# A change to a kernel

A Trainium2 kernel in Tile for eight cores. Each change is traced through the code before it is run; then its result is given, and at the end why.

## The inputs

From the reference program:

~~~python
kernel_name = 'mk_seq_postln_d1_jaxref_r8_d86d16'
_drawn_inputs = setup_float32
def setup_float32(seed: int=0):
    np.random.seed(seed)
    _w = jnp.asarray
    def _L0_attn_setup():
        import jax, jax.numpy as jnp
        import numpy as np
        B, S, D_IN, D_H = (8, 512, 128, 128)
        def _uniform(k, shape, bound):
            return jax.random.uniform(k, shape, jnp.float32, -bound, bound)
        def log_g(v):
            return jnp.where(v >= 0, jnp.log(jnp.where(v >= 0, v + 0.5, 1.0)), -jax.nn.softplus(-v))
        key = jax.random.key(0)
        ks = jax.random.split(key, 5)
        stdv = 1.0 / np.sqrt(D_IN)
        x = jax.random.normal(ks[0], (B, S, D_IN), jnp.float32)
        Wz = _uniform(ks[1], (D_H, D_IN), stdv)
        bz = _uniform(ks[2], (D_H,), stdv)
        Wh = _uniform(ks[3], (D_H, D_IN), stdv)
        bh = _uniform(ks[4], (D_H,), stdv)
        return {'x': x, 'Wz': Wz, 'bz': bz, 'Wh': Wh, 'bh': bh}
    _L0_attn_in = _L0_attn_setup()
    def _L0_ffn_setup():
        import jax, jax.numpy as jnp
        import numpy as np
        B, T, E, C, H, G = (2, 256, 8, 128, 256, 16)
        key = jax.random.key(0)
        ks = jax.random.split(key, 7)
        return {'hidden_states': jax.random.normal(ks[0], (B, T, C), jnp.float32), 'w_red': jax.random.normal(ks[1], (C, G), jnp.float32) * 0.02, 'wg': jax.random.normal(ks[2], (E, G), jnp.float32), 'W1': jax.random.normal(ks[3], (E, C, H), jnp.float32) * 0.02, 'b1': jax.random.normal(ks[4], (E, H), jnp.float32) * 0.02, 'W2': jax.random.normal(ks[5], (E, H, C), jnp.float32) * 0.02, 'b2': jax.random.normal(ks[6], (E, C), jnp.float32) * 0.02}
    _L0_ffn_in = _L0_ffn_setup()
    _d = {'L0_attn_x': _L0_attn_in['x'], 'L0_attn_Wz': _L0_attn_in['Wz'], 'L0_attn_bz': _L0_attn_in['bz'], 'L0_attn_Wh': _L0_attn_in['Wh'], 'L0_attn_bh': _L0_attn_in['bh'], 'L0_ffn_w_red': _L0_ffn_in['w_red'], 'L0_ffn_wg': _L0_ffn_in['wg'], 'L0_ffn_W1': _L0_ffn_in['W1'], 'L0_ffn_b1': _L0_ffn_in['b1'], 'L0_ffn_W2': _L0_ffn_in['W2'], 'L0_ffn_b2': _L0_ffn_in['b2']}
    _x0 = _d['L0_attn_x']
    _d['L0_attn_x'] = jax.random.normal(jax.random.fold_in(jax.random.key(0), 1), (8, 512, 128), dtype=_x0.dtype)
    del _x0
    return _d
def setup_float32(seed=0):
    import zlib
    import numpy as np
    out = dict(_drawn_inputs(seed))
    spreads = {}
    factors = {'L0_attn_bz': 8.0,
     'L0_ffn_w_red': 8.0,
     'L0_ffn_wg': 8.0,
     'L0_ffn_W1': 8.0,
     'L0_ffn_b1': 8.0,
     'L0_ffn_W2': 8.0,
     'L0_ffn_b2': 8.0}
    for name, (base, spread) in spreads.items():
        noise = np.random.default_rng([zlib.crc32(name.encode()), seed]).standard_normal(out[name].shape)
        drawn = base * np.exp(spread * noise) if base else spread * noise
        out[name] = jnp.asarray(drawn.astype(out[name].dtype))
    for name, factor in factors.items():
        out[name] = (out[name] * factor).astype(out[name].dtype)
    return out
def setup_inputs():
    return {k: jnp.asarray(v).astype(jnp.bfloat16) for k, v in setup_float32(0).items()}
~~~

## The kernel

This version passes the check below. Lines that stand in the diff are not repeated here, as marked.

~~~python
# ... lines 1 to 4 stand in the diff
ALU = mybir.AluOpType
ACTF = mybir.ActivationFunctionType
AX = mybir.AxisListType
EPS = 1e-5
BIG = 1e30
def input_shard_spec():
    return {"L0_attn_x": (("core_a", "core_b", "hbm"), None, None)}
def kernel(tc, ins, outs):
    nc = tc.nc
    V, A, G, P = nc.vector, nc.scalar, nc.gpsimd, nc.tensor
    x = ins["L0_attn_x"]
    Wz, bz, Wh, bh = (ins["L0_attn_" + k] for k in ("Wz", "bz", "Wh", "bh"))
    w_red, wg, W1, b1, W2, b2 = (
        ins["L0_ffn_" + k] for k in ("w_red", "wg", "W1", "b1", "W2", "b2")
    )
    out = outs[0]
    with (
        tc.sbuf_pool(name="sb", bufs=1) as sb,
        tc.psum_pool(name="ps", bufs=1) as ps,
        tc.manual_schedule(),
    ):
        dums = {}
# ... lines 27 to 34 stand in the diff
        wgs = sb.tile([8, 16], BF16, name="wgs")
        w1 = sb.tile([128, 8, 128, 2], BF16, name="w1")
# ... lines 37 to 48 stand in the diff
            return t
        def diag(src, fill, name):
            t = sb.tile([128, 128], BF16, name=name)
            G.affine_select(out=t[:], in_=src[:], compare_op=ALU.is_equal, fill=fill, base=0,
                            pattern=[[-1, 128]], channel_multiplier=1)
# ... lines 54 to 60 stand in the diff
        G.dma_start(out=bias[:, 1:2], in_=bh[:].rearrange("(p o) -> p o", o=1))
        mhalf = const(G, [128, 2], F32, -0.5, "mhalf")
        identf = sb.tile([8, 8], F32, name="identf")
        V.tensor_copy(identf[:], ident[0:8, 0:8])
# ... lines 65 to 71 stand in the diff
        for o in (0, 4):
            G.affine_select(out=nb[:], in_=nb[:], compare_op=ALU.not_equal, fill=0.0, base=-o,
                            pattern=[[-1, 4]], channel_multiplier=1)
        b2a = const(V, [128, 2, 128], BF16, 0.0, "b2a")
# ... lines 76 to 81 stand in the diff
        load(b2a[32:40], b2[:, None, :].to_broadcast([8, 2, 128]))
        load(
# ... lines 84 to 98 stand in the diff
            if tag not in dums:
                ndum[0] += 1
                pd = bank(tag, [128, 512], F32, f"pd{ndum[0]}")
                dums[tag] = pd
# ... lines 103 to 356 stand in the diff
            G.iota(iota40[:, o : o + 8], pattern=[[1, 8]], base=0, channel_multiplier=0,
# ... lines 358 to 422 stand in the diff
~~~

## The check

Each version is built for the chip and then run in the instruction-level simulator with its race detector on. The run must end, and the outputs must be finite and agree with the reference within bounds. A version can fail by a data race, a semaphore race, a deadlock, NaN or inf, wrong values, a read of memory that it has not written, or a refusal by the build. The simulator fills memory that was never written with NaN and refuses most reads of bytes that still belong to an earlier tile. Tile gives a tile its slot at its first write; tiles of one tag take their slots in the order in which the code first writes them, while other ready work may be reordered; a deadlock over slots is found when the kernel is built.

## Change 1, to the kernel above

~~~diff
--- before.py
+++ after.py
@@ -1,4 +1,9 @@
 from concourse import mybir
+from concourse.libnrt import (
+    PhysicalAddress,
+    get_dma_mask_from_physical,
+    logical_to_physical_core_id,
+)
 F32 = mybir.dt.float32
 BF16 = mybir.dt.bfloat16
 U32 = mybir.dt.uint32
@@ -27,8 +32,7 @@
         def bank(tag, shape, dt, name):
             dums.pop(tag, None)
             return ps.tile(shape, dt, name=name, tag=tag, bufs=1)
-        xin = sb.tile([128, 2, 2, 128], BF16, name="xin")
-        xr = x[0, :, :].rearrange("(h p j) c -> h p j c", h=2, j=2)
+        xin = sb.tile([128, 4, 128], BF16, name="xin")
         wzh = sb.tile([128, 2, 128], BF16, name="wzh")
         bias = sb.tile([128, 2], BF16, name="bias")
         wred = sb.tile([128, 16], BF16, name="wred")
@@ -37,12 +41,12 @@
         w2 = sb.tile([128, 8, 2, 128], BF16, name="w2")
         def load(o, i):
             nc.sync.dma_start(out=o, in_=i)
-        load(xin[:, 0], xr[0])
+        load(xin[:, 0], x[0, 0:128, :])
         load(wzh[:, 1], Wh[:, :])
         load(wzh[:, 0], Wz[:, :])
+        load(xin[:, 1:4], x[0, 128:512, :].rearrange("(t p) c -> p t c", p=128))
+        load(bias[:, 0:1], bz[:].rearrange("(p o) -> p o", o=1))
         load(wred[:], w_red[:, :])
-        load(bias[:, 0:1], bz[:].rearrange("(p o) -> p o", o=1))
-        load(xin[:, 1], xr[1])
         def const(eng, shape, dt, val, name):
             t = sb.tile(shape, dt, name=name)
             eng.memset(t[:], val)
@@ -54,7 +58,7 @@
             return t
         warm = const(V, [128, 1], F32, 0.0, "warm")
         dz = const(V, [128, 512], BF16, 0.0, "dz")
-        A.activation(warm[:], warm[:], ACTF.Sigmoid)
+        A.activation(warm[:], warm[:], ACTF.Gelu)
         one = const(G, [128, 128], BF16, 1.0, "one")
         ident = diag(one, 0.0, "ident")
         G.dma_start(out=wgs[:], in_=wg[:, :])
@@ -65,7 +69,8 @@
         cb = sb.tile([128, 128], BF16, name="cb")
         V.tensor_scalar(cb[:], ident[:], -1.0 / 128, None, ALU.add)
         cf = sb.tile([128, 136], F32, name="cf")
-        V.tensor_copy(cf[:, 0:128], cb[:])
+        V.tensor_scalar(cf[:, 0:128], cb[:], 0.25, None, ALU.mult)
+        wrx = sb.tile([128, 8], F32, name="wrx")
         big = const(V, [8, 16], F32, 1e4, "big")
         b1a = const(V, [128, 4, 128, 2], BF16, 0.0, "b1a")
         nb = const(G, [8, 4], F32, -BIG, "nb")
@@ -76,6 +81,7 @@
         four = const(V, [128, 128], BF16, 4.0, "four")
         onehot = const(V, [128, 4, 128], BF16, 0.0, "onehot")
         epsb = const(V, [128, 1], F32, (EPS / 128.0) ** 0.5, "epsb")
+        half = const(V, [128, 1], F32, 0.5, "half")
         iota40 = sb.tile([128, 40], F32, name="iota40")
         load(w1[:].rearrange("c e q k -> c e (q k)"), W1[:, :, :].rearrange("e c h -> c e h"))
         load(b1a[32:40].rearrange("e p q k -> e p (q k)"), b1[:, None, :].to_broadcast([8, 4, 256]))
@@ -84,15 +90,18 @@
             w2[:].rearrange("q e k c -> q e (k c)"),
             W2[:, :, :].rearrange("e (q k) c -> q e (k c)", k=2),
         )
-        xT = sb.tile([128, 2, 128, 2], BF16, name="xT")
-        xTf = sb.tile([128, 2, 128, 2], F32, name="xTf")
-        H = sb.tile([128, 2, 128, 2], F32, name="H")
-        bsc = sb.tile([128, 4], F32, name="bsc")
+        xT = sb.tile([128, 512], BF16, name="xT")
+        xTf = sb.tile([128, 512], F32, name="xTf")
+        H = sb.tile([128, 512], F32, name="H")
+        CH = (slice(0, 128), slice(128, 384), slice(384, 512))
+        def ts(t):
+            return slice(128 * t, 128 * t + 128)
+        bsc = sb.tile([128, 3], F32, name="bsc")
         wT = sb.tile([128, 2, 128], BF16, name="wT")
-        gate = [{}, {}]
+        gate = [{}, {}, {}]
         ndum = [0]
         def copy(eng, o, i):
-            (A.copy if eng is A else V.tensor_copy)(o, i)
+            (A.copy if eng is A else eng.tensor_copy)(o, i)
         def dummy(tag, n, cols=128):
             if n == 0:
                 return
@@ -103,254 +112,211 @@
             pd = dums[tag]
             for _ in range(n):
                 P.matmul(pd[:, 0:cols], lhsT=dz[:, 0:128], rhs=dz[:, 0:cols], start=True, stop=True)
-        def xpose(h):
-            px = bank(f"b{h}", [128, 2, 128], BF16, f"px{h}")
-            for j in range(2):
-                P.transpose(px[:, j], xin[:, h, j], ident[:])
-            copy((V, A)[h], xT[:, h], px[:].rearrange("d j p -> d p j"))
-        def proj(h, which=((1, "p"), (0, "z"))):
-            rhs = xT[:, h].rearrange("d p j -> d (p j)")
-            for i, name in which:
-                tag = ("c0", "c1", "b2", "b3")[2 * h + 1 - i]
-                kp = bank(tag, [128, 256], F32, f"kp{h}{name}")
-                gate[h][name] = kp
-                P.matmul(kp[:], lhsT=wT[:, i], rhs=rhs, start=True, stop=True)
-        def gates_act(h):
-            kp, kz = gate[h]["p"], gate[h]["z"]
-            for n in ("sg", "zs", "a", "g", "b"):
-                gate[h][n] = sb.tile([128, 256], F32, name=f"{n}{h}")
-            A.activation(gate[h]["sg"][:], kp[:], ACTF.Sigmoid, bias=bsc[:, 1:2])
-            A.activation(gate[h]["zs"][:], kz[:], ACTF.Sigmoid, bias=bsc[:, 0:1])
-            A.activation(gate[h]["a"][:], kz[:], ACTF.Sigmoid, bias=bsc[:, 2:3], scale=-1.0)
-        def gates_dve(h, i):
-            g = gate[h]
-            if i == 0:
-                V.scalar_tensor_tensor(g["g"][:], g["p"][:], bsc[:, 3:4], g["sg"][:], ALU.add, ALU.max)
+        def xpose(lo, hi, tag):
+            px = bank(tag, [128, hi - lo, 128], BF16, f"px{lo}")
+            for t in range(lo, hi):
+                P.transpose(px[:, t - lo], xin[:, t], ident[:])
+            return px
+        def proj(c, i, name, dst):
+            gate[c][name] = dst
+            P.matmul(dst, lhsT=wT[:, i], rhs=xT[:, CH[c]], start=True, stop=True)
+        def gt(c, n):
+            if n not in gate[c]:
+                w = CH[c].stop - CH[c].start
+                gate[c][n] = sb.tile([128, w], F32, name=f"{n}{c}")[:]
+            return gate[c][n]
+        def g_th(c):
+            A.activation(gt(c, "th"), gate[c]["p"], ACTF.Tanh, bias=bsc[:, 1:2], scale=0.25)
+        def g_tz(c):
+            A.activation(gt(c, "tz"), gate[c]["z"], ACTF.Tanh, bias=bsc[:, 0:1], scale=0.5)
+        def g_a(c):
+            A.activation(gt(c, "a"), gate[c]["tz"], ACTF.Identity, bias=half[:], scale=-0.5)
+        def g_u(c):
+            V.scalar_tensor_tensor(gt(c, "u"), gate[c]["p"], bsc[:, 2:3], gate[c]["th"], ALU.add, ALU.max)
+        def g_tp(c, eng):
+            eng.tensor_scalar(gt(c, "tp"), gate[c]["tz"], 1.0, None, ALU.add)
+        def g_b(c):
+            V.scalar_tensor_tensor(gt(c, "b"), gate[c]["u"], 1.0, gate[c]["tp"], ALU.add, ALU.mult)
+        def scan(c):
+            o = CH[c].start
+            V.tensor_tensor_scan(
+                H[:, CH[c]], gate[c]["a"], gate[c]["b"], H[:, o - 1 : o] if o else 2.0, ALU.mult, ALU.add
+            )
+        land = nc.dram_tensor("land", [8, 512, 128], BF16)
+        S = {}
+        def buf(name, shape, dt=F32):
+            return sb.tile(shape, dt, name=name)
+        lga = buf("lga", [128, 4, 8])
+        mxa = buf("mxa", [128, 4, 8])
+        ixa = buf("ixa", [128, 4, 8], U32)
+        ssqa = buf("ssqa", [128, 4])
+        rstda = buf("rstda", [128, 4])
+        wa = buf("wa", [128, 4, 2])
+        junk = buf("junk", [128, 2, 128])
+        x1a = buf("x1a", [128, 4, 128], BF16)
+        Da = buf("Da", [128, 4, 2, 128], BF16)
+        oha = buf("oha", [128, 512], BF16)
+        xma = [buf(f"xm{c}", [128, 2, CH[c].stop - CH[c].start], BF16) for c in range(3)]
+        gha = [buf(f"gh{c}", [128, 8, CH[c].stop - CH[c].start], BF16) for c in range(3)]
+        za = buf("za", [128, 4, 128])
+        sta = buf("sta", [128, 4, 6])
+        mva = buf("mva", [128, 4, 2])
+        r2a = buf("r2a", [128, 4])
+        ota = [buf(f"ot{t}", [128, 128], BF16) for t in range(4)]
+        def chunk(t):
+            c = (0, 1, 1, 2)[t]
+            o = 128 * t - CH[c].start
+            return c, slice(o, o + 128)
+        def yc(t, tag):
+            S["psy", t] = bank(tag, [128, 136], F32, f"psy{t}")
+            P.matmul(S["psy", t][:, 0:128], lhsT=xT[:, ts(t)], rhs=cb[:], start=True, stop=False)
+        def yr(t):
+            P.matmul(S["psy", t][:, 128:136], lhsT=xTf[:, ts(t)], rhs=wrx[:], start=False, stop=False)
+        def yh(t):
+            P.matmul(S["psy", t][:], lhsT=H[:, ts(t)], rhs=cf[:], start=False, stop=True)
+        def logits(t):
+            V.tensor_copy(lga[:, t], S["psy", t][:, 128:136])
+        def square(t):
+            A.activation(junk[:, t % 2], S["psy", t][:, 0:128], ACTF.Square, scale=128.0 ** -0.5,
+                         bias=epsb[:], accum_out=ssqa[:, t : t + 1])
+        def rstd(lo, hi):
+            G.tensor_tensor(rstda[:, lo:hi], ssqa[:, lo:hi], mhalf[:, 0 : hi - lo], ALU.pow)
+        def argmax(tt):
+            for t in tt:
+                V.max(mxa[:, t], lga[:, t])
+            for t in tt:
+                V.max_index(ixa[:, t], mxa[:, t], lga[:, t])
+        def mask(t, s, eng):
+            if s == 0:
+                eng.tensor_scalar(Da[:, t, 0], ident4[:], ixa[:, t, 0:1], None, ALU.is_gt)
             else:
-                V.tensor_tensor(g["b"][:], g["g"][:], g["zs"][:], ALU.mult)
-        def scan(h):
-            init = 0.5 if h == 0 else H[:, 0, 127, 1:2]
-            V.tensor_tensor_scan(
-                H[:, h].rearrange("d p j -> d (p j)"), gate[h]["a"][:], gate[h]["b"][:],
-                init, ALU.mult, ALU.add,
-            )
-        every = [sb.tile([128, 8, 256], BF16, name=f"every{h}") for h in range(2)]
-        ots = [sb.tile([128, 256], BF16, name=f"ot{h}") for h in range(2)]
-        S = [{}, {}]
-        def T(h, name, shape, dt=F32):
-            t = sb.tile(shape, dt, name=f"{name}_{h}")
-            S[h][name] = t
-            return t
-        def yc(h, j):
-            if h == 0:
-                S[h]["psy", j] = bank(("b0", "c2")[j], [128, 136], F32, f"psy0{j}")[:]
+                eng.tensor_scalar(Da[:, t, 1], identb[:], ixa[:, t, 0:1], None, ALU.is_le)
+        def hot(t, eng):
+            eng.tensor_scalar(onehot[:, t, 0:40], iota40[:], ixa[:, t, 0:1], None, ALU.is_equal)
+        def ohT(lo, hi, tag, eng):
+            pso = bank(tag, [128, hi - lo, 128], F32, f"pso{lo}")
+            for t in range(lo, hi):
+                P.matmul(pso[:, t - lo], lhsT=onehot[:, t], rhs=ident[:], start=True, stop=True)
+            copy(eng, oha[:, 128 * lo : 128 * hi], pso[:].rearrange("e j t -> e (j t)"))
+        def x1mul(t, eng):
+            o, i, r = x1a[:, t], S["psy", t][:, 0:128], rstda[:, t : t + 1]
+            if eng is A:
+                A.activation(o, i, ACTF.Copy, scale=r)
             else:
-                if j == 0:
-                    S[h]["t"] = bank("b1", [128, 2, 136], F32, "psy1")
-                S[h]["psy", j] = S[h]["t"][:, j]
-            P.matmul(S[h]["psy", j][:, 0:128], lhsT=xT[:, h, :, j], rhs=cb[:], start=True, stop=False)
-        def yr(h, j):
-            P.matmul(S[h]["psy", j][:, 128:136], lhsT=xTf[:, h, :, j], rhs=cf[:, 128:136],
-                     start=False, stop=False)
-        def yh(h, j):
-            P.matmul(S[h]["psy", j], lhsT=H[:, h, :, j], rhs=cf[:], start=False, stop=True)
-        def logits(h):
-            lg = T(h, "lg", [128, 2, 8])
-            for j in range(2):
-                V.tensor_copy(lg[:, j], S[h]["psy", j][:, 128:136])
-        def squares(h):
-            psy = [S[h]["psy", j] for j in range(2)]
-            ssq = T(h, "ssq", [128, 2])
-            junk = T(h, "junk", [128, 2, 128])
-            rstd = T(h, "rstd", [128, 2])
-            if h == 0:
-                for j in range(2):
-                    A.activation(junk[:, j], psy[j][:, 0:128], ACTF.Square, scale=128.0 ** -0.5,
-                                 bias=epsb[:], accum_out=ssq[:, j : j + 1])
-                    G.tensor_tensor(rstd[:, j : j + 1], ssq[:, j : j + 1], mhalf[:, 0:1], ALU.pow)
-            else:
-                bst = T(h, "bst", [128, 2, 6])
-                bmv = T(h, "bmv", [128, 2, 2])
-                for j in range(2):
-                    V.bn_stats(bst[:, j], psy[j][:, 0:128])
-                for j in range(2):
-                    V.bn_aggr(bmv[:, j], bst[:, j])
-                V.tensor_scalar(ssq[:], bmv[:, :, 1], EPS, None, ALU.add)
-                G.tensor_tensor(rstd[:], ssq[:], mhalf[:], ALU.pow)
-        def argmax(h):
-            lg = S[h]["lg"]
-            mx = T(h, "mx", [128, 2, 8])
-            ix = T(h, "ix", [128, 2, 8], U32)
-            for j in range(2):
-                V.max(mx[:, j], lg[:, j])
-            for j in range(2):
-                V.max_index(ix[:, j], mx[:, j], lg[:, j])
-        def masks(h):
-            ix = S[h]["ix"]
-            D = T(h, "D", [128, 2, 2, 128], BF16)
-            for j in range(2):
-                V.tensor_scalar(D[:, j, 0], ident4[:], ix[:, j, 0:1], None, ALU.is_gt)
-                V.tensor_scalar(D[:, j, 1], identb[:], ix[:, j, 0:1], None, ALU.is_le)
-        def hot(h, eng):
-            ix = S[h]["ix"]
-            for j in range(2):
-                eng.tensor_scalar(onehot[:, 2 * h + j, 0:40], iota40[:], ix[:, j, 0:1], None, ALU.is_equal)
-        def ohT(h, eng):
-            pso = bank(("c3", "b2")[h], [128, 2, 128], F32, f"pso{h}")
-            oh = T(h, "oh", [128, 256], BF16)
-            for j in range(2):
-                P.matmul(pso[:, j], lhsT=onehot[:, 2 * h + j], rhs=ident[:], start=True, stop=True)
-            copy(eng, oh[:], pso[:].rearrange("e j t -> e (j t)"))
-        def x1mul(h):
-            psy, rstd = [S[h]["psy", j] for j in range(2)], S[h]["rstd"]
-            x1 = T(h, "x1", [128, 2, 128], BF16)
-            for j in range(2):
-                if h == 0:
-                    A.activation(x1[:, j], psy[j][:, 0:128], ACTF.Copy, scale=rstd[:, j : j + 1])
-                else:
-                    V.tensor_scalar(x1[:, j], psy[j][:, 0:128], rstd[:, j : j + 1], None, ALU.mult)
-        def xmask_pe(h, j):
-            x1, D = S[h]["x1"], S[h]["D"]
-            if j == 0:
-                T(h, "xm", [128, 2, 256], BF16)
-                if h == 0:
-                    S[h]["px"] = [bank(t, [128, 2, 128], F32, f"psx{t}")[:] for t in ("b2", "b3")]
-                else:
-                    t = bank("b3", [128, 2, 2, 128], F32, "psx1")
-                    S[h]["px"] = [t[:, 0], t[:, 1]]
-            P.matmul(S[h]["px"][j], lhsT=x1[:, j], rhs=D[:, j].rearrange("t s u -> t (s u)"),
+                V.tensor_scalar(o, i, r, None, ALU.mult)
+        def xmask_pe(t, tag):
+            S["px", t] = bank(tag, [128, 2, 128], F32, f"psx{t}")
+            P.matmul(S["px", t][:], lhsT=x1a[:, t], rhs=Da[:, t].rearrange("t s u -> t (s u)"),
                      start=True, stop=True)
-        def xmask_out(h, j, eng):
-            copy(eng, S[h]["xm"][:, :, j * 128 : (j + 1) * 128], S[h]["px"][j])
-        def score_a(h):
-            lg, rstd, mx = (S[h][k] for k in ("lg", "rstd", "mx"))
-            nh = T(h, "nh", [128, 2])
-            bi = T(h, "bi", [128, 2])
-            th = T(h, "th", [128, 2, 8])
-            G.tensor_scalar(nh[:], rstd[:], -0.5, None, ALU.mult)
-            G.tensor_tensor(bi[:], mx[:, :, 0], nh[:], ALU.mult)
-            G.tensor_scalar(bi[:], bi[:], -1.0, None, ALU.mult)
-            for j in range(2):
-                A.activation(th[:, j], lg[:, j], ACTF.Tanh,
-                             bias=bi[:, j : j + 1], scale=nh[:, j : j + 1])
-        def score_b(h):
-            th, ix = S[h]["th"], S[h]["ix"]
-            sr = T(h, "sr", [128, 2])
-            m = T(h, "m", [128, 2, 2])
-            w = T(h, "w", [128, 2, 2])
-            V.tensor_scalar(th[:], th[:], 1.0, None, ALU.add)
-            V.tensor_scalar(m[:, :, 0], ix[:, :, 0], 4.0, None, ALU.is_lt)
-            V.reciprocal(th[:], th[:])
-            V.tensor_scalar(m[:, :, 1], ix[:, :, 0], 4.0, None, ALU.is_ge)
-            V.tensor_reduce(sr[:], th[:], AX.X, ALU.add)
-            V.tensor_scalar(sr[:], sr[:], 2.0, -8.0, ALU.mult, ALU.add)
-            V.reciprocal(sr[:], sr[:])
-            V.tensor_tensor(w[:], m[:], sr[:, :, None].to_broadcast([128, 2, 2]), ALU.mult)
-        def l1(h, p):
-            oh, xm = S[h]["oh"], S[h]["xm"]
-            gh = S[h].get("gh") or T(h, "gh", [128, 8, 256], BF16)
-            p1 = bank(f"c{p}", [128, 2, 256], F32, f"p1_{h}{p}")
+        def xmask_out(t, eng):
+            c, sl = chunk(t)
+            copy(eng, xma[c][:, :, sl], S["px", t][:])
+        th = buf("th", [128, 4, 8])
+        sr = buf("sr", [128, 4])
+        msel = buf("msel", [128, 4, 2])
+        def score_a(lo, hi):
+            n, r = hi - lo, slice(lo, hi)
+            G.tensor_tensor(th[:, r], mxa[:, r, 0:1].to_broadcast([128, n, 8]), lga[:, r], ALU.subtract)
+            G.tensor_tensor(th[:, r], th[:, r], rstda[:, r, None].to_broadcast([128, n, 8]), ALU.mult)
+            A.activation(th[:, r], th[:, r], ACTF.Tanh, scale=0.5)
+        def score_b(lo, hi):
+            n, r = hi - lo, slice(lo, hi)
+            V.tensor_scalar(th[:, r], th[:, r], 1.0, None, ALU.add)
+            V.tensor_scalar(msel[:, r, 0], ixa[:, r, 0], 4.0, None, ALU.is_lt)
+            V.reciprocal(th[:, r], th[:, r])
+            V.tensor_scalar(msel[:, r, 1], ixa[:, r, 0], 4.0, None, ALU.is_ge)
+            V.tensor_reduce(sr[:, r], th[:, r], AX.X, ALU.add)
+            V.tensor_scalar(sr[:, r], sr[:, r], 2.0, -8.0, ALU.mult, ALU.add)
+            V.reciprocal(sr[:, r], sr[:, r])
+            V.tensor_tensor(wa[:, r], msel[:, r], sr[:, r, None].to_broadcast([128, n, 2]), ALU.mult)
+        def l1(c, p):
+            xm, n = xma[c], CH[c].stop - CH[c].start
+            p1 = bank(("c0 c1 c2 c0", "c1 c2 c0 c3", "c1 c2 c0 c3")[c].split()[p], [128, 2, n], F32, f"p1_{c}{p}")
             for k in range(2):
                 P.matmul(p1[:, k], lhsT=w1[:, p, :, k], rhs=xm[:, 0], start=True, stop=False)
                 P.matmul(p1[:, k], lhsT=w1[:, 4 + p, :, k], rhs=xm[:, 1], start=False, stop=False)
-                P.matmul(p1[:, k], lhsT=b1a[:, p, :, k], rhs=oh[:], start=False, stop=True)
-            A.activation(gh[:, 2 * p : 2 * p + 2], p1[:], ACTF.Gelu)
-        def l2(h, j, lo, hi):
-            oh, gh = S[h]["oh"], S[h]["gh"]
-            js = slice(j * 128, (j + 1) * 128)
+                P.matmul(p1[:, k], lhsT=b1a[:, p, :, k], rhs=oha[:, CH[c]], start=False, stop=True)
+            A.activation(gha[c][:, 2 * p : 2 * p + 2], p1[:], ACTF.Gelu)
+        def l2(t, tag, lo=0, hi=8):
+            c, sl = chunk(t)
             if lo == 0:
-                p2 = bank(f"b{h + 2 * j}", [128, 2, 128], F32, f"p2_{h}{j}")
-                S[h]["p2", j] = p2
-                P.matmul(p2[:], lhsT=oh[:, js], rhs=b2a[:], start=True, stop=False)
-            p2 = S[h]["p2", j]
+                S["p2", t] = bank(tag, [128, 2, 128], F32, f"p2_{t}")
+                P.matmul(S["p2", t][:], lhsT=oha[:, ts(t)], rhs=b2a[:], start=True, stop=False)
             for i in range(lo, hi):
                 p, k = i // 2, i % 2
-                P.matmul(p2[:], lhsT=gh[:, i, js], rhs=w2[:, p::4, k, :], start=False, stop=(i == 7))
-        def ln2_z(h, j, s):
-            w, x1 = S[h]["w"], S[h]["x1"]
-            z, p2 = S[h].get("z") or T(h, "z", [128, 2, 128]), S[h]["p2", j]
-            V.scalar_tensor_tensor(z[:, j], p2[:, s], w[:, j, s : s + 1], z[:, j] if s else x1[:, j],
+                P.matmul(S["p2", t][:], lhsT=gha[c][:, i, sl], rhs=w2[:, p::4, k, :], start=False,
+                         stop=(i == 7))
+        def l2s(t, s, tag):
+            c, sl = chunk(t)
+            ps_ = bank(tag, [128, 128], F32, f"p2_{t}{s}")
+            S["p2", t, s] = ps_
+            P.matmul(ps_[:], lhsT=oha[:, ts(t)], rhs=b2a[:, s], start=True, stop=False)
+            for i in range(8):
+                p, k = i // 2, i % 2
+                P.matmul(ps_[:], lhsT=gha[c][:, i, sl], rhs=w2[:, p + 4 * s, k, :], start=False,
+                         stop=(i == 7))
+        def ln2_z(t, s):
+            p2 = S["p2", t, s][:] if ("p2", t, s) in S else S["p2", t][:, s]
+            V.scalar_tensor_tensor(za[:, t], p2, wa[:, t, s : s + 1], za[:, t] if s else x1a[:, t],
                                    ALU.mult, ALU.add)
-        def ln2_st(h, j):
-            st = S[h].get("st") or T(h, "st", [128, 2, 6])
-            V.bn_stats(st[:, j], S[h]["z"][:, j])
-        def ln2_ag(h, j):
-            mv = S[h].get("mv") or T(h, "mv", [128, 2, 2])
-            V.bn_aggr(mv[:, j], S[h]["st"][:, j])
-        def ln2_r(h, j):
-            r2 = S[h].get("r2") or T(h, "r2", [128, 2])
-            V.tensor_scalar(r2[:, j : j + 1], S[h]["mv"][:, j, 1:2], EPS, None, ALU.add)
-            G.tensor_tensor(r2[:, j : j + 1], r2[:, j : j + 1], mhalf[:, 0:1], ALU.pow)
-        def ln2(h):
-            ln2_z(h, 0, 0)
-            ln2_z(h, 0, 1)
-            ln2_st(h, 0)
-            ln2_ag(h, 0)
-            ln2_r(h, 0)
-            ln2_z(h, 1, 0)
-            ln2_z(h, 1, 1)
-            ln2_st(h, 1)
-            ln2_ag(h, 1)
-            ln2_r(h, 1)
-            norm2(h, 0)
-            norm2(h, 1)
-        def norm2(h, j):
-            z, mv, r2 = (S[h][k] for k in ("z", "mv", "r2"))
-            V.tensor_scalar(ots[h][:, j * 128 : (j + 1) * 128], z[:, j], mv[:, j, 0:1],
-                            r2[:, j : j + 1], ALU.subtract, ALU.mult)
-        def wtrans(i, tag, eng):
+        def ln2_st(t):
+            V.bn_stats(sta[:, t], za[:, t])
+            V.bn_aggr(mva[:, t], sta[:, t])
+            V.tensor_scalar(r2a[:, t : t + 1], mva[:, t, 1:2], EPS, None, ALU.add)
+            G.tensor_tensor(r2a[:, t : t + 1], r2a[:, t : t + 1], mhalf[:, 0:1], ALU.pow)
+        def norm2(t):
+            V.tensor_scalar(ota[t][:], za[:, t], mva[:, t, 0:1], r2a[:, t : t + 1],
+                            ALU.subtract, ALU.mult)
+        def route(arm, src, dst):
+            base = arm.logical - arm.logical % 8
+            a, b = (logical_to_physical_core_id(base + r) for r in (src, dst))
+            return PhysicalAddress.from_phys(b), get_dma_mask_from_physical(a, b)
+        def send(cc, t):
+            for arm in tc.SwitchCoreId([mybir.EngineType.Pool, mybir.EngineType.SP], n=128):
+                rank = arm.logical % 8
+                if rank:
+                    pa, mask = route(arm, rank, 0)
+                    cc.remote_dma(land[rank, ts(t), :], ota[t][:], remote_sem=cc.sems[t],
+                                  local_sem=cc.sems[4 + t], pid=pa.pnc, routing_id=pa.rid,
+                                  dma_engine_mask=mask)
+                    if t == 3:
+                        for q in range(4):
+                            cc.wait_inc(cc.sems[4 + q], mask.bit_count(), acquire_for_writing=[ota[q][:]],
+                                        block_collective=True)
+                else:
+                    if t == 0:
+                        cc.wait_entry_barrier(synchronizes=[land[:]])
+                    total = sum(route(arm, r, 0)[1].bit_count() for r in range(1, 8))
+                    cc.wait_inc(cc.sems[t], total, acquire=[land[:, ts(t), :]])
+                    nc.sync.dma_start(
+                        out=out[1:8, ts(t), :].rearrange("r (a t) c -> r a (t c)", t=8),
+                        in_=land[1:8, ts(t), :].rearrange("r (a t) c -> r a (t c)", t=8),
+                    )
+        def own(t):
+            A.dma_start(out=out[0, ts(t), :], in_=ota[t][:])
+        def wtrans(i, tag):
             pw = bank(tag, [128, 128], BF16, f"pw{i}")
             P.transpose(pw[:], wzh[:, i], ident[:])
-            copy(eng, wT[:, i], pw[:])
+            if i:
+                A.activation(wT[:, 1], pw[:], ACTF.Copy, scale=2.0)
+            else:
+                V.tensor_copy(wT[:, 0], pw[:])
+        wsq = buf("wgsq", [8, 16])
+        wss = buf("wgssq", [8, 1])
+        wgn = buf("wgn", [8, 16])
+        wrT = buf("wrT", [16, 128])
+        wgT = buf("wgT", [16, 8])
         dummy("c0", 3, 512)
         dummy("c0", 2)
-        xpose(0)
+        px = xpose(0, 1, "b0")
+        V.tensor_copy(xT[:, 0:128], px[:, 0])
         dummy("c0", 2)
-        wtrans(1, "b2", A)
+        wtrans(1, "b2")
         dummy("c0", 3)
-        wtrans(0, "b3", V)
-        proj(0, ((1, "p"),))
-        sq = sb.tile([8, 16], F32, name="wgsq")
-        ssq = sb.tile([8, 1], F32, name="wgssq")
-        wgn = sb.tile([8, 16], F32, name="wgn")
-        wrT = sb.tile([16, 128], F32, name="wrT")
-        wgT = sb.tile([16, 8], F32, name="wgT")
-        A.activation(sq[:], wgs[:], ACTF.Square, accum_out=ssq[:])
-        G.tensor_tensor(ssq[:], ssq[:], mhalf[0:8, 0:1], ALU.pow)
-        G.tensor_copy(xTf[:, 0], xT[:, 0])
-        G.tensor_copy(b1a[0:8].rearrange("e p q k -> e p (q k)"), nb[:, :, None].to_broadcast([8, 4, 256]))
-        V.tensor_copy(bsc[:, 1:2], bias[:, 1:2])
-        V.tensor_scalar(bsc[:, 3:4], bias[:, 1:2], 0.5, None, ALU.add)
-        pr = bank("c3", [16, 128], F32, "pr")
-        P.matmul(pr[:], lhsT=wred[:], rhs=cb[:], start=True, stop=True)
-        proj(0, ((0, "z"),))
-        V.tensor_copy(bsc[:, 0:1], bias[:, 0:1])
-        V.tensor_scalar(bsc[:, 2:3], bias[:, 0:1], -1.0, None, ALU.mult)
-        gates_act(0)
-        V.tensor_copy(wrT[:], pr[:])
-        V.scalar_tensor_tensor(wgn[:], big[:], ssq[:, 0:1], wgs[:], ALU.min, ALU.mult)
-        yc(0, 0)
-        yc(0, 1)
-        pg = bank("b2", [16, 8], F32, "pg")
-        P.transpose(pg[:], wgn[:], identf[:])
-        gates_dve(0, 0)
-        V.tensor_copy(wgT[:], pg[:])
-        xpose(1)
-        pwr = bank("c3", [128, 8], F32, "pwr")
-        dummy("b3", 2)
-        P.matmul(pwr[:], lhsT=wrT[:], rhs=wgT[:], start=True, stop=True)
-        gates_dve(0, 1)
-        V.tensor_copy(cf[:, 128:136], pwr[:])
-        scan(0)
-        dummy("b3", 4)
-        proj(1)
-        yr(0, 0)
-        yr(0, 1)
-        dummy("b1", 4)
-        yh(0, 0)
-        yh(0, 1)
-        dummy("b1", 22)
-        G.tensor_copy(xTf[:, 1], xT[:, 1])
+        wtrans(0, "b3")
+        kp = bank("c2", [128, 128], F32, "kp0p")
+        proj(0, 1, "p", kp[:])
+        A.activation(wsq[:], wgs[:], ACTF.Square, accum_out=wss[:])
         for o in (0, 32):
             if o == 0:
                 G.memset(iota40[:], -1.0)
@@ -358,65 +324,147 @@
                    allow_small_or_imprecise_dtypes=True)
         ident4 = diag(four, 0.0, "ident4")
         identb = diag(four, 1e9, "identb")
-        gates_act(1)
-        gates_dve(1, 0)
-        gates_dve(1, 1)
+        G.tensor_copy(xTf[:, 0:128], xT[:, 0:128])
+        G.tensor_tensor(wss[:], wss[:], mhalf[0:8, 0:1], ALU.pow)
+        G.tensor_copy(b1a[0:8].rearrange("e p q k -> e p (q k)"), nb[:, :, None].to_broadcast([8, 4, 256]))
+        V.tensor_scalar(bsc[:, 1:2], bias[:, 1:2], 0.5, None, ALU.mult)
+        V.tensor_scalar(bsc[:, 2:3], bias[:, 1:2], 2.0, None, ALU.mult)
+        kz = bank("c1", [128, 128], F32, "kp0z")
+        proj(0, 0, "z", kz[:])
+        g_th(0)
+        V.tensor_scalar(bsc[:, 0:1], bias[:, 0:1], 0.5, None, ALU.mult)
+        g_tz(0)
+        g_a(0)
+        px = xpose(1, 4, "b1")
+        A.copy(xT[:, 128:512], px[:].rearrange("d j p -> d (j p)"))
+        V.scalar_tensor_tensor(wgn[:], big[:], wss[:, 0:1], wgs[:], ALU.min, ALU.mult)
+        g_u(0)
+        pr = bank("c3", [16, 128], F32, "pr")
+        P.matmul(pr[:], lhsT=wred[:], rhs=cb[:], start=True, stop=True)
+        pg = bank("b2", [16, 8], F32, "pg")
+        P.transpose(pg[:], wgn[:], identf[:])
+        V.tensor_copy(wrT[:], pr[:])
+        V.tensor_copy(wgT[:], pg[:])
+        g_tp(0, V)
+        g_b(0)
+        yc(0, "b0")
+        pwr = bank("c3", [128, 8], F32, "pwr")
+        P.matmul(pwr[:], lhsT=wrT[:], rhs=wgT[:], start=True, stop=True)
+        scan(0)
+        V.tensor_copy(wrx[:], pwr[:])
+        V.tensor_scalar(cf[:, 128:136], pwr[:], 0.25, None, ALU.mult)
+        kp = bank("c2", [128, 256], F32, "kp1p")
+        proj(1, 1, "p", kp[:])
+        kz = bank("c1", [128, 256], F32, "kp1z")
+        proj(1, 0, "z", kz[:])
+        G.tensor_copy(xTf[:, 128:512], xT[:, 128:512])
+        yr(0)
+        yh(0)
+        k2 = bank("c3", [128, 2, 128], F32, "kp2")
+        proj(2, 1, "p", k2[:, 0])
+        proj(2, 0, "z", k2[:, 1])
+        g_th(1)
         logits(0)
-        squares(0)
+        square(0)
+        rstd(0, 1)
+        argmax((0,))
+        g_tz(1)
+        mask(0, 0, V)
+        mask(0, 1, V)
+        hot(0, G)
+        g_tp(1, G)
+        g_u(1)
+        x1mul(0, A)
+        g_a(1)
+        dummy("b1", 8)
+        xmask_pe(0, "b2")
+        xmask_out(0, A)
+        ohT(0, 1, "b3", V)
+        g_b(1)
         scan(1)
-        argmax(0)
-        masks(0)
-        hot(0, G)
-        x1mul(0)
-        for j in range(2):
-            yc(1, j)
-            yr(1, j)
-            yh(1, j)
-            xmask_pe(0, j)
-        xmask_out(0, 0, V)
-        xmask_out(0, 1, A)
-        ohT(0, A)
         l1(0, 0)
+        l1(0, 1)
+        for t, tag in ((1, "b1"), (2, "b0")):
+            yc(t, tag)
+            yr(t)
+            yh(t)
+        square(1)
+        square(2)
+        rstd(1, 3)
+        l1(0, 2)
+        l1(0, 3)
         logits(1)
-        squares(1)
-        argmax(1)
-        masks(1)
-        x1mul(1)
-        hot(1, V)
-        l1(0, 1)
-        l1(0, 2)
-        xmask_pe(1, 0)
-        xmask_pe(1, 1)
-        xmask_out(1, 0, V)
-        xmask_out(1, 1, V)
-        l1(0, 3)
-        ohT(1, V)
-        l2(0, 0, 0, 6)
-        l2(0, 1, 0, 6)
+        logits(2)
+        argmax((1, 2))
+        mask(1, 0, V)
+        mask(1, 1, V)
+        mask(2, 0, G)
+        mask(2, 1, G)
+        x1mul(1, V)
+        x1mul(2, V)
+        xmask_pe(1, "b2")
+        xmask_pe(2, "b1")
+        hot(1, G)
+        hot(2, G)
+        xmask_out(1, V)
+        xmask_out(2, V)
+        l2(0, "b0", 0, 8)
+        ohT(1, 3, "b3", V)
+        g_th(2)
+        g_tz(2)
+        g_a(2)
+        g_u(2)
+        g_tp(2, G)
         l1(1, 0)
-        l2(0, 0, 6, 8)
-        l2(0, 1, 6, 8)
-        score_a(0)
-        score_a(1)
-        score_b(0)
-        score_b(1)
+        g_b(2)
+        scan(2)
         l1(1, 1)
+        score_a(0, 3)
+        score_b(0, 3)
+        yc(3, "b2")
+        yr(3)
+        yh(3)
+        square(3)
+        rstd(3, 4)
+        logits(3)
+        argmax((3,))
+        mask(3, 0, V)
+        mask(3, 1, V)
+        hot(3, G)
+        x1mul(3, V)
         l1(1, 2)
+        xmask_pe(3, "b1")
+        xmask_out(3, V)
+        ohT(3, 4, "b3", V)
         l1(1, 3)
-        outr = out[:, :, :].rearrange("r (h p j) c -> h p r (j c)", h=2, j=2)
-        with tc.collective(
-            replica_groups=[list(range(8))], shared_outs=[every[0][:], every[1][:]], sems=2
-        ) as cc:
-            def send(h):
-                cc.remote_dma_broadcast_einops(
-                    every[h][:], ots[h][:], remote_sem=cc.sems[h], repeat="R p f -> S p R f"
-                )
-                cc.wait_inc(cc.sems[h], 16, acquire=[every[h][:]])
-                nc.sync.dma_start(out=outr[h], in_=every[h][:])
-            ln2(0)
-            send(0)
-            l2(1, 0, 0, 6)
-            l2(1, 0, 6, 8)
-            l2(1, 1, 0, 8)
+        score_a(3, 4)
+        def ln2(t):
+            ln2_z(t, 0)
+            ln2_z(t, 1)
+            ln2_st(t)
+        ln2(0)
+        score_b(3, 4)
+        norm2(0)
+        with tc.collective(replica_groups=[list(range(8))], shared_outs=[land[:]], sems=8) as cc:
+            send(cc, 0)
+            l1(2, 0)
+            l1(2, 1)
+            l1(2, 2)
+            l1(2, 3)
+            l2(1, "b2")
             ln2(1)
-            send(1)
+            norm2(1)
+            send(cc, 1)
+            l2(2, "b1")
+            ln2(2)
+            norm2(2)
+            send(cc, 2)
+            own(0)
+            own(1)
+            l2s(3, 0, "b0")
+            l2s(3, 1, "b3")
+            ln2(3)
+            own(2)
+            norm2(3)
+            send(cc, 3)
+            own(3)
~~~

### Trace

1. Hunks in order.
- Imports: `PhysicalAddress`, `get_dma_mask_from_physical`, `logical_to_physical_core_id`.
- `xin` becomes [128,4,128], with tokens contiguous per block; two loads.
- `warm` uses Gelu. `cf[:, 0:128]` is scaled by 0.25. `wrx` and `half` are new.
- `xT`, `xTf`, `H` become flat [128,512]; chunks `CH` are 0:128, 128:384, 384:512.
- Gates move from Sigmoid to Tanh; routing, the second expert layer (`l2`, `l2s`) and second norm go per block t=0..3, the first expert layer (`l1`) per chunk, over PSUM tags b0..b3 and c0..c3.
- The broadcast into `every` becomes a unicast into DRAM `land`, with eight semaphores, `SwitchCoreId`, and `own`.
- The main sequence is reordered.

2. Token layout. `load(xin[:, 0], x[0, 0:128, :])` and `"(t p) c -> p t c"` put token 128t+p at `xin[p, t]`. Each transpose gives columns 128t..128t+127 of `xT`. The px copies cover 0:128 and 128:512. `scan` walks columns in order and seeds from `H[:, 127:128]`, then `H[:, 383:384]`. Outputs use `ts(t)`, which is the same order. Indices agree.

3. Does the Tanh form give the old gates? `wT[:, 1]` is copied with `scale=2.0`, so the PSUM value is 2p. `th` = tanh(0.25·2p + 0.5·bh) = 2·sig(p+bh) − 1. `u` = max(2p + 2bh, th), so u+1 = 2·max(p+bh+0.5, sig). `tp` = tanh(0.5(kz+bz)) + 1 = 2z. Hence b = 4gz. `a` = 0.5 − 0.5·tz = 1 − z. The seed 2.0 is 4·0.5, so H is four times the old H. `V.tensor_scalar(cf[:, 0:128], cb[:], 0.25` and `cf[:, 128:136]` scaled by 0.25 remove the four. `yr` reads the unscaled `wrx`, correct for the residual x. The factors are powers of two, exact in bf16. The scaling closes.

4. Who writes the new operands? `bsc` 1 and 2 come before `g_th(0)` and `g_u(0)`; `bsc` 0 comes before `g_tz(0)`. `half` is memset early. `wrx` and the `cf` tail are written after `pwr` and before `yr(0)`/`yh(0)`. `xTf` 0:128 and 128:512 are written before `yr(0)` and `yr(1)`. `oha` is written for 0, 1–2 and 3 ahead of `l1` on chunks 0, 1, 2. All have a writer.

5. Slots, bufs=1: does any tile get its bank while an older one still has a reader later in the code?
- b0: px0, psy0 (last read `x1mul(0, A)`), psy2 (last read `x1mul(2, V)`), p2_0 (`ln2(0)`), p2_30.
- b1: px1, dummies, psy1 (last read `x1mul(1, V)`, before `xmask_pe(2, "b1")`), psx2, psx3, p2_2.
- b2: pw1, pg, psx0, psx1, psy3 (last read `x1mul(3, V)`), p2_1.
- b3: pw0, pso0, pso1, pso3, p2_31.
- c0: dummies, p1_00, p1_03, p1_12, p1_22.
- c1: kp0z, kp1z (read by `g_tz(1)`), p1_01, p1_10, p1_20.
- c2: kp0p, kp1p (last read `g_u(1)`), p1_02, p1_11, p1_21.
- c3: pr, pwr, kp2 (last read `g_u(2)`, before `l1(1, 3)`), p1_13, p1_23.
Every last read stands before the next first write. Sizes: [128,2,256] F32 is 2048 bytes, one bank.

6. Can the engine queues still block one another? The tightest spot is chunk 0 routing. V stops at the `ohT(0, 1, "b3", V)` copy, which needs PE, which needs `hot(0, G)`. G stands behind `rstd(0, 1)`, which needs `square(0)` on A, after `g_th(1)`. None of these needs V's later work. `g_b(1)` needs `g_tp(1, G)`, which needs `g_tz(1)` on A, before `x1mul(0, A)`. At `yh(1)` PE waits for `scan(1)`, already ahead in V. At `psy3`, `yh(3)` needs `scan(2)`, issued before `l1(1, 1)`. `score_a(0, 3)` on A needs only G and earlier V results. No cycle.

7. PSUM accumulation. `yc` starts the group with `start=True` on columns 0:128. The PSUM page says that clears the bits of the whole bank for the written quadrants, so `yr` (start=False) overwrites 128:136, and `yh` adds on all 136. Every psy now owns its bank, so no second start intervenes. `kp2` holds two one-matmul groups; the second start clears bits but leaves data. `p1` closes k=0 before k=1. `l2` starts at `lo == 0` and stops at i==7; so does `l2s`. Sound.

8. Engine legality. The PSUM page bars GpSimd from PSUM. The G operations `g_tp`, `mask(2, ...)`, `hot`, `score_a` and `xTf` copies touch only SBUF tiles. `g_u` has one PSUM tensor, `p`, with `th` in SBUF. `ln2_z` likewise. `mask` on G uses the uint32 `ixa` pointer; the `hot` form on G already takes such a pointer. The Trainium skill does not state whether `is_gt` differs there; nothing printed refuses it. `rstd` uses at most two columns of `mhalf`, which has two.

9. Scores and experts. `th` = tanh(0.5·rstd·(mx − lg)), equal to the removed `bi`/`nh` form. `w2[:, p + 4 * s, k, :]` in `l2s` is the s half of `w2[:, p::4, k, :]`, with `b2a[:, s]`. `chunk(1)`, `chunk(2)` give columns 0:128, 128:256 of chunk 1. Correct.

10. Exchange. Ranks 1..7 write `land[rank, ts(t), :]`, disjoint by rank and t. Each raises `cc.sems[t]` at rank 0 and its own `cc.sems[4 + t]`. Rank 0 waits for `total`, the sum of seven `bit_count()` values from the same `route(arm, r, 0)` the senders use. Each t has its own semaphore, so t=1 arrivals cannot satisfy t=0. At t=3 each sender waits for sems 4..7, one mask count each. `ota[t]` is never rewritten, so early reuse cannot occur.

11. Does rank 0 stall its peers? Its waits may hold Pool or SP, but peers consume nothing rank 0 computes. Is `land` safe at entry? `wait_entry_barrier(synchronizes=[land[:]])` stands only in rank 0's arm; rank 0 issues no `remote_dma`. Whether `remote_dma` itself waits on entry in the sender is not printed. `land` is written once per rank and block, and read only after `acquire=[land[:, ts(t), :]]`. No conflicting access follows from the printed lines.

12. Output coverage. On rank 0, `own(t)` writes `out[0, ts(t), :]` and the copies write `out[1:8, ts(t), :]`; with t=8, 128 tokens split as 16×8, so all bytes are covered. Ranks 1..7 write only their local row 0, where formerly every core wrote everything. The result is complete if it is taken from rank 0; which core's `out` is compared is not printed.

13. Weighing. No definite fault was found. The riskiest new access is rank 0's read of `land`, closed by `cc.wait_inc(cc.sems[t], total, acquire=...)`. Residual risks are the entry barrier in one arm only, and incomplete outputs on the other ranks (a NaN if these were read). The forecast is a pass.

Verdict before the run: it passes the check (chance of passing: 71 in 100).

### Result

The version passed the check.

## Why change 1 passed

A near version deadlocked:

~~~text
concourse.bass_interp.DeadlockException: Deadlock detected!
Tile p1_03_348 (needed by I-349, InstMatmult from kernel.py::236) is waiting for a slot of tag 'c3' of pool 'ps' (bufs=1); all of that tag's slots are held by kp2_273.
If the tiles on a line above must be live at the same time, raise bufs= for their tag or give some of them another tag.
Core 0, ins I-350, InstMatmult from kernel.py::237 deadlocked waiting for instruction I-349, InstMatmult from kernel.py::236 to start in instruction I-350
Core 0, ins I-351, InstMatmult from kernel.py::238 deadlocked waiting for instruction I-350, InstMatmult from kernel.py::237 to start in instruction I-351
[cut]
~~~

From that version to this one:

~~~diff
--- before.py
+++ after.py
@@ -232,5 +232,5 @@
         def l1(c, p):
             xm, n = xma[c], CH[c].stop - CH[c].start
-            p1 = bank(f"c{p}", [128, 2, n], F32, f"p1_{c}{p}")
+            p1 = bank(("c0 c1 c2 c0", "c1 c2 c0 c3", "c1 c2 c0 c3")[c].split()[p], [128, 2, n], F32, f"p1_{c}{p}")
             for k in range(2):
                 P.matmul(p1[:, k], lhsT=w1[:, p, :, k], rhs=xm[:, 0], start=True, stop=False)
~~~

The tightest place is tag `c3`. `k2 = bank("c3", [128, 2, 128], F32, "kp2")` takes it early and keeps it until `g_th(2)`, `g_tz(2)` and `g_u(2)` have read it, and those calls stand after `l1(0, 3)`.

The near version chose `f"c{p}"`, so `l1(0, 3)` asked for `c3`. Its message says `p1_03_348`, needed by I-349, waits for a slot of `c3` held by `kp2_273`; I-350 waits for I-349, and I-351 for I-350. The part of the message shown does not name the missing readers. From the code they are likely `g_th(2)` and `g_tz(2)` on the Scalar engine, behind the Gelu of `l1(0, 3)`, and `g_u(2)` on the Vector engine, behind `xmask_out(1, V)`, which needs `xmask_pe(1, "b2")`, behind the blocked matmul on the Tensor engine.

The rule, shown by the message and the `bufs=1` in `bank`: a tile gets its slot only when the holder is released, so all readers of the old tile must be able to run without the new one.

This version's row `"c0 c1 c2 c0"` puts `p1_03` on `c0`, whose holder `p1_00` is read by the earlier Gelu of `l1(0, 0)`. Chunk 1 first uses `c3` in `l1(1, 3)`, after `g_u(2)`.

The trace in hindsight. The forecast was right. Step 5 decided it: it listed `p1_03` under c0 and `kp2` under c3 with its last read `g_u(2)` before `l1(1, 3)`; recounting all eight tags agrees. Step 6 checked the queues.

Step 11 is false of `cc.wait_inc` in "its waits may hold Pool or SP": rank 0's `cc.wait_inc` has no `block_collective=True`, so it only declares the count and holds no engine; in that arm only the later `nc.sync.dma_start` that reads `land` waits for the count. What `wait_entry_barrier` holds is not printed.

Step 13 named the `land` read as riskiest, while the near run broke at c3. The pass settles, for the simulator, the entry barrier and the other ranks' partial outputs; both doubts rested on unprinted behaviour. Chip behaviour: not run.

To carry over. When a change reassigns tags in a `bufs=1` PSUM pool under a manual schedule, check for each new tile that every reader of the tag's previous tile stands earlier in code and does not queue behind work that needs the new tile.
